# A change to a kernel

A Trainium2 kernel in raw Bass. Each change is traced through the code before it is run; then its result is given, and at the end why.

## The inputs

From the reference program:

~~~python
kernel_name = 'mk_seq_preln_d1_jaxref_r8_b95a69'
~~~

The reference program's inputs, by name, type and shape:

~~~text
L0_attn_x: float32 [4, 512, 128]
L0_attn_ln_g: float32 [128]
L0_attn_ln_b: float32 [128]
L0_attn_W_in: float32 [128, 512]
L0_attn_conv_w: float32 [256, 4]
L0_attn_conv_b: float32 [256]
L0_attn_W_xp: float32 [256, 40]
L0_attn_W_dt: float32 [8, 256]
L0_attn_b_dt: float32 [256]
L0_attn_A_log: float32 [256, 16]
L0_attn_D_param: float32 [256]
L0_attn_W_out: float32 [256, 128]
L0_attn_res_scale: float32 [1]
L0_ffn_t_emb: float32 [4, 128]
L0_ffn_sw1: float32 [128, 256]
L0_ffn_sb1: float32 [256]
L0_ffn_sw3: float32 [128, 256]
L0_ffn_sb3: float32 [256]
L0_ffn_sw2: float32 [256, 128]
L0_ffn_sb2: float32 [128]
L0_ffn_w1: float32 [8, 128, 128]
L0_ffn_b1: float32 [8, 128]
L0_ffn_w2: float32 [8, 128, 128]
L0_ffn_b2: float32 [8, 128]
~~~

## The kernel

This version passes the check below. Parts that the changes do not touch are left out, as marked.

~~~python
import concourse.bass as bass
from concourse import mybir
from contextlib import ExitStack
SEQS, T, D = 4, 512, 128
E, N, R, TAPS = 256, 16, 8, 4
HALF = 2
CH = T // 128
EXPERTS, CLASS = 8, T // 8
HID = 256
VECS = 2 + 5 * HALF + EXPERTS
VECS1 = 2 + 2 * HALF
EPS = 1e-5
# ... lines 13 to 74 stand in the diff
def classes_of(e):
    return [next(j for j in range(8) if experts_of(j)[k] == e) for k in range(2)]
def build(nc, x, ln_g, ln_b, W_in, conv_w, conv_b, W_xp, W_dt, b_dt, A_log, D_param, W_out, res_scale,
          sw1, sb1, sw3, sb3, sw2, sb2, w1, b1, w2, b2, route, out):
    f32, bf16 = mybir.dt.float32, mybir.dt.bfloat16
    ALU, ACT = mybir.AluOpType, mybir.ActivationFunctionType
    USES = bank_uses()
    bc_scratch = nc.dram_tensor("bc_scratch", (SEQS, N, 2, T), f32, kind="Internal").ap()
    with ExitStack() as ctx:
        def sb(name, shape, dt=f32):
            return ctx.enter_context(nc.sbuf_tensor(name, shape, dt))
        def ps(name, shape):
            return ctx.enter_context(nc.psum_tensor(name, shape, f32))
        def sem(name):
            return ctx.enter_context(nc.semaphore(name))
        ident = sb("ident", [128, 128])
        vec_rows, vec_rows2 = sb("vec_rows", [VECS1, 128]), sb("vec_rows2", [VECS - VECS1, 128])
        cols = sb("cols", [128, VECS])
        g_col, b_col = cols[:, 0:1], cols[:, 1:2]
        cb_col, dtb_col, d_col, sb1_col, sb3_col = (cols[:, 2 + 2 * i:4 + 2 * i] for i in range(5))
        b1_col = cols[:, 12:VECS]
        w_in = sb("w_in", [128, 2 * E])
        w_conv = sb("w_conv", [128, TAPS, E])
        xp_in = sb("xp_in", [128, HALF, R + 2 * N])
        w_xp = sb("w_xp", [128, HALF, ROWS])
        w_dt = sb("w_dt", [ROWS, E])
        a_log, a_exp, a_neg = sb("a_log", [128, HALF, N]), sb("a_exp", [128, HALF, N]), sb("a_neg", [128, HALF, N])
        w_out = sb("w_out", [128, HALF, D])
        rs_col = sb("rs_col", [128, 1])
        w_s1, w_s3, w_s2 = sb("w_s1", [128, HID]), sb("w_s3", [128, HID]), sb("w_s2", [128, HALF, D])
# ... lines 105 to 115 stand in the diff
        bexp, brelu, bln, bcor = (sb(n, [128, HALF, T]) for n in ("bexp", "brelu", "bln", "bcor"))
        dt, wdt = sb("dt", [128, 2, HALF, T]), sb("wdt", [128, 2, HALF, T])
        bcbc = sb("bcbc", [128, RING * STATES, 2, T])
        decay_sb = sb("decay_sb", [128, DECAYS - 2, T])
        drive = sb("drive", [128, DRIVES, HALF, T])
        h = sb("h", [128, 2, HALF, T])
        hc = sb("hc", [128, HCS, HALF, T])
        xn = hc[:, 0:2].rearrange("p r h t -> p (r h t)").rearrange("p (b c d) -> p b c d", b=SEQS, c=CH)
        yd, yg = sb("yd", [128, HALF, T]), sb("yg", [128, HALF, T])
        taps = yd[:, :, :].rearrange("p h t -> p (h t)").rearrange("p (e k) -> p e k", k=TAPS)
        w_e2 = yg[:, :, :].rearrange("p h t -> p (h t)").rearrange("p (e c) -> p e c", e=EXPERTS)
        x1, x1b = sb("x1", [128, CH, D]), sb("x1b", [128, CH, D])
        xn2, xT = sb("xn2", [128, CH, D]), sb("xT", [128, T])
        hs1, hs = sb("hs1", [128, HALF, T]), yd
        he = sb("he", [128, EXPERTS, 2 * CLASS])
        fo = hs1[:, 0]
        res = sb("res", [128, 2, CH, D])
        decay_ps = [ps(f"decay{i}", [128, T]) for i in range(2)]
        decay = [decay_sb[:, i, :] for i in range(DECAYS - 2)] + [bk[:, :] for bk in decay_ps]
        yacc = ps("yacc", [128, HALF, T])
        bank = [ps(f"bank{i}", [128, T]) for i in range(BANKS)]
        early = [yacc[:, 0, :], yacc[:, 1, :], decay_ps[1][:, :]]
        x_in = [sem(f"x_in{b}") for b in range(SEQS)]
        in_vecs, in_vecs2, in_w_in, in_w_mid, in_w_scan, in_w_ffn = (
            sem(n) for n in ("in_vecs", "in_vecs2", "in_w_in", "in_w_mid", "in_w_scan", "in_w_ffn"))
# ... lines 141 to 148 stand in the diff
        bcbc_in = [sem(f"bcbc_in{i}") for i in range(RING)]
        babs_ok, brelu_ok, bexp_ok, bln_ok = (sem(n) for n in ("babs_ok", "brelu_ok", "bexp_ok", "bln_ok"))
        bcor_ok, bcor2_ok, bsum_ok, dt_ok, wdt_ok = (sem(n) for n in ("bcor_ok", "bcor2_ok", "bsum_ok", "dt_ok", "wdt_ok"))
        filled = sem("filled")
        freed = [sem(f"freed{i}") for i in range(BANKS)]
        decay_ok, drive_ok, scan_ok, hc_ok, yacc_ok = (
            sem(n) for n in ("decay_ok", "drive_ok", "scan_ok", "hc_ok", "yacc_ok"))
        yd_ok, yg_ok, x1_ok, x1b_ok, xn2_ok, xT_ok = (sem(n) for n in ("yd_ok", "yg_ok", "x1_ok", "x1b_ok", "xn2_ok", "xT_ok"))
        hs1_ok, hs_ok, he_ok, fo_ok, res_ok = (sem(n) for n in ("hs1_ok", "hs_ok", "he_ok", "fo_ok", "res_ok"))
        stored = sem("stored")
        def tokens(v):
# ... lines 160 to 166 stand in the diff
                                 op=ALU.add).then_inc(bsum_ok, halves)
            elif s == "dt":
                eng.wait_ge(bln_ok, done)
                eng.wait_ge(bsum_ok, done)
                on.tensor_tensor(out=dt[:, b % 2, hfs], in0=bln[:, hfs, :], in1=brelu[:, hfs, :],
                                 op=ALU.add).then_inc(dt_ok, halves)
            else:
                eng.wait_ge(dt_ok, done)
                if b == 0:
# ... lines 176 to 188 stand in the diff
        @block.sync
        def _(sp):
            for b in range(SEQS):
                for jj in range(2):
                    sp.dma_start(xin[64 * jj:64 * jj + 64, b], tokens(x[b])[jj]).then_inc(x_in[b], 16)
                if b == 0:
                    sp.dma_start(w_in[:, :], W_in).then_inc(in_w_in, 16)
                    sp.dma_start(taps.rearrange("p e k -> p (e k)"),
# ... lines 197 to 219 left out
            for item in order("SP"):
# ... lines 221 to 232 left out
                if item[0] == "store":
                    b = item[1]
# ... lines 235 to 237 left out
            sp.wait_ge(stored, 32 * SEQS)
        @block.gpsimd
        def _(pool):
            chain, tt = [0], nc.gpsimd.tensor_tensor
            def link(ins):
                chain[0] += 1
                ins.then_inc(pool_chain, 1)
                pool.wait_ge(pool_chain, chain[0])
# ... lines 246 to 265 stand in the diff
                    pool.wait_ge(wdt_ok, 2 * (b + 1))
                if g % STATES == 0:
                    pool.wait_ge(bcbc_in[g // STATES % RING], 16 * (g // STATES // RING + 1))
                if g >= DRIVES:
                    pool.wait_ge(scan_ok, 2 * (g - DRIVES + 1))
                nc.gpsimd.tensor_tensor(out=drive[:, g % DRIVES], in0=wdt[:, b % 2],
                                        in1=bcbc[:, g % (RING * STATES), 0, :].unsqueeze(1).broadcast_to([128, HALF, T]),
                                        op=ALU.mult).then_inc(drive_ok, 1)
            for item in order("POOL"):
                s, b = item[0], item[1]
                if s == "unit":
                    g = N * b + item[2]
                    if g == 0:
                        pool.wait_ge(bcbc_in[0], 16)
                        for hf in range(HALF):
                            pool.wait_ge(wdt_ok, hf + 1)
                            nc.gpsimd.tensor_tensor(out=drive[:, 0, hf], in0=wdt[:, 0, hf], in1=bcbc[:, 0, 0, :],
                                                    op=ALU.mult).then_inc(drive_ok, 1)
                        for ahead in range(1, LEAD):
                            unit(ahead)
                    if g + LEAD < N * SEQS:
# ... lines 287 to 310 stand in the diff
                    if b >= 1:
                        pool.wait_ge(res_ok, b)
                    tt(out=x1b[:, :, :], in0=x1[:, :, :], in1=bias_tok[:, :, :], op=ALU.add).then_inc(x1b_ok, 1)
        @block.scalar
        def _(act):
            fn = nc.scalar.activation
# ... lines 317 to 320 left out
            def full(step, b):
                u = USES[step, b]
                act.wait_ge(filled, u + 1)
                return bank[u % BANKS], u % BANKS
            def log_exp():
                nc.scalar.preload_act_table_set("natural_log_exp_and_others")
            def decays(g):
                b, n = divmod(g, N)
                for hf in range(HALF):
# ... lines 330 to 336 left out
                    if r >= DECAYS:
                        act.wait_ge(scan_ok, r - DECAYS + 1)
                    fn(decay[r % DECAYS], dt[:, b % 2, hf, :], ACT.Exp,
                       scale=a_neg[:, hf, n:n + 1]).then_inc(decay_ok, 1)
            for item in order("ACT"):
                s, b = item[0], item[1]
                if s == "unit":
                    g = N * b + item[2]
                    if g == 0:
                        act.wait_ge(aneg_ok, 1)
                        for ahead in range(LEAD):
                            decays(ahead)
                    if g + LEAD < N * SEQS:
# ... lines 350 to 367 stand in the diff
                    act.wait_ge(xnT_ok, b + 1)
                    act.sem_inc(freed[k], 1)
                elif s in ("u0", "u1"):
                    m, k = full(s, b)
                    hf = int(s[1])
# ... lines 373 to 380 stand in the diff
                    m, k = full(s, b)
                    hf = int(s[1])
                    if b >= 2:
# ... lines 384 to 391 stand in the diff
                    act.wait_ge(small_ok, b + 1)
                    act.sem_inc(freed[k], 1)
                elif s in ("soft", "relu", "exp", "ln"):
                    for hfs in ([slice(0, 1), slice(1, 2)] if b == 0 else [slice(0, HALF)]):
                        halves, done = hfs.stop - hfs.start, 2 * b + hfs.stop
                        if s in ("soft", "relu"):
                            for hf in range(hfs.start, hfs.stop):
                                m, k = full(f"dt{hf}", b)
                                if b >= 1:
                                    act.wait_ge(bcor2_ok, 2 * b)
# ... lines 402 to 410 left out
                        if s in ("soft", "ln"):
                            act.wait_ge(bexp_ok, done)
                            fn(bln[:, hfs, :], bexp[:, hfs, :], ACT.Ln, bias=1.0).then_inc(bln_ok, halves)
                        if s == "soft":
                            act.wait_ge(brelu_ok, hfs.stop)
                            act.sem_inc(freed[k], 1)
                elif s == "tr2":
                    m, k = full(s, b)
                    fn(xT[:, :], m[:, :], ACT.Identity).then_inc(xT_ok, 1)
                    act.wait_ge(xT_ok, b + 1)
                    act.sem_inc(freed[k], 1)
                elif s in ("s0", "s1"):
# ... lines 423 to 430 stand in the diff
                    m, k = full(s, b)
                    for i in range(4):
# ... lines 433 to 440 stand in the diff
                    m, k = full(s, b)
                    fn(fo[:, :], m[:, :], ACT.Identity).then_inc(fo_ok, 1)
                    act.wait_ge(fo_ok, b + 1)
                    act.sem_inc(freed[k], 1)
        @block.tensor
        def _(pe):
            mm = nc.tensor.matmul
            def take(step, b):
                u = USES[step, b]
                if u >= BANKS:
                    pe.wait_ge(freed[u % BANKS], u // BANKS)
                return bank[u % BANKS]
            def accumulate(g):
# ... lines 454 to 457 left out
                for hf in range(HALF):
                    ins = mm(yacc[:, hf, :], ident[:, :], hc[:, g % HCS, hf], start=(n == 0), stop=(n == N - 1))
                ins.then_inc(yacc_ok, 1)
            for item in order("PE"):
                s, b = item[0], item[1]
                if s == "unit":
                    n = item[2]
                    g = N * b + n
                    if g == 0:
                        pe.wait_ge(xnT_ok, SEQS)
                    if n >= 1:
# ... lines 469 to 475 stand in the diff
                    pe.wait_ge(in_vecs, 16 * 4)
                    nc.tensor.transpose(take(s, b)[:, 0:VECS1], vec_rows[:, :], ident[0:VECS1, 0:VECS1]).then_inc(filled, 1)
                elif s == "cols2":
                    pe.wait_ge(in_vecs2, 16 * 4)
                    rows = VECS - VECS1
                    nc.tensor.transpose(take(s, b)[:, 0:rows], vec_rows2[:, :], ident[0:rows, 0:rows]).then_inc(filled, 1)
                elif s == "bias":
                    pe.wait_ge(in_w_ffn, 16 * 10)
                    m = take(s, b)
                    for c in range(CH):
# ... lines 486 to 513 stand in the diff
                        ins.then_inc(filled, 1)
                elif s in ("z0", "z1"):
                    m = take(s, b)
                    hf = int(s[1])
                    mm(m[:, :], w_in[:, E + hf * 128:E + (hf + 1) * 128], xnT[:, b, TAPS - 1:],
                       start=True, stop=True).then_inc(filled, 1)
                elif s == "xd":
                    m = take(s, b)
                    if b == 0:
                        pe.wait_ge(xpw_ok, 3 * HALF)
                    pe.wait_ge(u2_ok, 2 * (b + 1))
                    for hf in range(HALF):
                        ins = mm(m[0:ROWS, :], w_xp[:, hf, :], u2[:, b % 2, hf], start=(hf == 0), stop=(hf == 1))
# ... lines 527 to 535 left out
                elif s == "wo":
                    m = take(s, b)
                    pe.wait_ge(yg_ok, b + 1)
                    for c in range(CH):
                        for hf in range(HALF):
                            ins = mm(m[:, c * D:(c + 1) * D], yg[:, hf, c * 128:(c + 1) * 128], w_out[:, hf, :],
                                     start=(hf == 0), stop=(hf == 1))
                    ins.then_inc(filled, 1)
                elif s == "tr2":
                    m = take(s, b)
                    pe.wait_ge(xn2_ok, CH * (b + 1))
                    for c in range(CH):
                        ins = nc.tensor.transpose(m[:, c * 128:(c + 1) * 128], xn2[:, c, :], ident[:, :])
                    ins.then_inc(filled, 1)
                elif s in ("s0", "s1", "g0", "g1"):
                    m = take(s, b)
                    hf = int(s[1])
                    pe.wait_ge(xT_ok, b + 1)
                    w = w_s1 if s[0] == "s" else w_s3
                    mm(m[:, :], w[:, hf * 128:(hf + 1) * 128], xT[:, :], start=True, stop=True).then_inc(filled, 1)
                elif s in ("eu0", "eu1"):
                    m = take(s, b)
                    for i in range(4):
                        e = 4 * int(s[2]) + i
                        for k, j in enumerate(classes_of(e)):
                            ins = mm(m[:, i * 128 + k * CLASS:i * 128 + (k + 1) * CLASS], w_e1[:, e, :],
                                     xT[:, j * CLASS:(j + 1) * CLASS], start=True, stop=True)
                    ins.then_inc(filled, 1)
# ... lines 564 to 582 stand in the diff
                    for c in range(CH):
                        ins = nc.tensor.transpose(m[:, c * 128:(c + 1) * 128], fo[:, c * 128:(c + 1) * 128], ident[:, :])
                    ins.then_inc(filled, 1)
        @block.vector
        def _(dve):
            v = nc.vector
            def full(step, b):
                u = USES[step, b]
                dve.wait_ge(filled, u + 1)
                return bank[u % BANKS], u % BANKS
            def stats(src, stat, mv, stat_ok, mv_ok, b):
                for c in range(CH):
                    v.bn_stats(out=stat[:, b, c, :], in_=src[:, c, :]).then_inc(stat_ok, 1)
# ... lines 596 to 601 stand in the diff
                v.tensor_scalar(bcor[:, hfs, :], bexp[:, hfs, :], 1.0, 1.0, ALU.add, ALU.subtract).then_inc(bcor_ok, halves)
                dve.wait_ge(bcor_ok, done)
                v.tensor_tensor(out=bcor[:, hfs, :], in0=bexp[:, hfs, :], in1=bcor[:, hfs, :],
                                op=ALU.subtract).then_inc(bcor2_ok, halves)
            for item in order("DVE"):
                s, b = item[0], item[1]
                if s == "unit":
                    n = item[2]
                    g = N * b + n
                    if g > 0:
                        dve.wait_ge(drive_ok, drives(g))
                    for hf in range(HALF):
# ... lines 614 to 617 left out
                        v.tensor_tensor_scan(h[:, g % 2, hf, :], decay[r % DECAYS], drive[:, g % DRIVES, hf], 0.0,
                                             ALU.mult, ALU.add).then_inc(scan_ok, 1)
                    dve.wait_ge(scan_ok, 2 * g + 2)
                    if g % STATES == 0:
                        dve.wait_ge(bcbc_in[g // STATES % RING], 16 * (g // STATES // RING + 1))
                    if g == 0:
                        dve.wait_ge(early_ok, SEQS - 1)
                    if g >= HCS:
                        dve.wait_ge(yacc_ok, g - HCS + 1)
                    v.tensor_tensor(out=hc[:, g % HCS], in0=h[:, g % 2],
                                    in1=bcbc[:, g % (RING * STATES), 1, :].unsqueeze(1).broadcast_to([128, HALF, T]),
                                    op=ALU.mult).then_inc(hc_ok, 1)
# ... lines 630 to 684 stand in the diff
                    dve.wait_ge(bias_ok, 1)
                    dve.sem_inc(freed[k], 1)
                    v.tensor_scalar(w_e2h[:, :, :], w_e2, 0.5, None, ALU.mult).then_inc(e2h_ok, 1)
                elif s == "soft":
                    for hf in range(HALF):
# ... lines 690 to 710 stand in the diff
                    if b >= 1:
                        dve.wait_ge(xn2_ok, CH * b)
                        dve.wait_ge(x1b_ok, b)
                    v.scalar_tensor_tensor(out=x1[:, :, :].rearrange("p c d -> p (c d)"), in0=m[:, :], scalar=rs_col[:, :],
                                           in1=xin[:, b].rearrange("p c d -> p (c d)"),
                                           op0=ALU.mult, op1=ALU.add).then_inc(x1_ok, 1)
                    dve.wait_ge(x1_ok, b + 1)
# ... lines 718 to 723 stand in the diff
                    dve.wait_ge(hs1_ok, 2 * b + hf + 1)
                    v.scalar_tensor_tensor(out=hs[:, hf], in0=m[:, :], scalar=sb3_col[:, hf:hf + 1], in1=hs1[:, hf],
                                           op0=ALU.add, op1=ALU.mult).then_inc(hs_ok, 1)
                    dve.wait_ge(hs_ok, 2 * b + hf + 1)
                    dve.sem_inc(freed[k], 1)
                elif s == "bt":
                    m, k = full(s, b)
# ... lines 731 to 765 left out
~~~

## The check

Each version is built for the chip and then run in the instruction-level simulator with its race detector on. The run must end, and the outputs must be finite and agree with the reference within bounds. A version can fail by a data race, a semaphore race, a deadlock, NaN or inf, wrong values, a read of memory that it has not written, or a refusal by the build. The simulator fills memory that was never written with NaN and refuses most reads of bytes that still belong to an earlier tile. The race detector takes semaphore waits and drains, with what follows from them, as order. Queue order serves between TensorE's matmuls and transposes, except in the row-tile case below; on another engine it does not order a compute instruction's write after an earlier compute instruction's read, whatever the distance. It also counts as data races, when nothing orders them, two engines on one PSUM bank and 32-partition quadrant, reads included; two matmuls from different row tiles of one tiling mode into one bank and quadrant; and two Pool instructions in which different Q7 cores both read or both write the same 16 partitions, the cores being counted from each operand's start partition. A wait on an engine's compute instruction covers its earlier compute instructions. Most reads of SBUF or PSUM bytes last written under another tensor's name are refused, padding included.

## Change 1, to the kernel above

~~~diff
--- before.py
+++ after.py
@@ -13,62 +13,75 @@
 KEEP = T + TAPS - 1
 STATES = 2
 RING = 4
-WARM = 16
+WARM2 = 14
+WARM = 7
 DECAYS, DRIVES, HCS, BANKS = 8, 4, 3, 4
 LEAD = 2
 AHEAD = 6
 ROW_DT, ROWS = 2 * N, 2 * N + R
 FIRST = {
     "PE": [("warm", 0), ("cols", 0), ("tr1", 0), ("u0a", 0), ("u0b", 0), ("u1a", 0), ("u1b", 0), ("z0", 0), ("z1", 0),
-           ("xd", 0), ("tr1_1", 0), ("dt", 0), ("tr1_2", 0), ("tr1_3", 0)],
-    "ACT": [("cols", 0), ("xn", 0), ("tr1", 0), ("u0", 0), ("u1", 0), ("z0", 0), ("z1", 0), ("log_exp", 0), ("xd", 0),
+           ("xd", 0), ("tr1", 1), ("dt", 0), ("tr1", 2), ("tr1", 3)],
+    "ACT": [("cols", 0), ("tr1", 0), ("a_exp", 0), ("u0", 0), ("u1", 0), ("z0", 0), ("z1", 0), ("log_exp", 0), ("xd", 0),
             ("soft", 0)],
-    "DVE": [("ln1", 0), ("weights", 0), ("cols", 0), ("ln1", 1), ("ln1", 2), ("ln1", 3), ("xres", 0),
-            ("xn", 1), ("xn", 2), ("xn", 3), ("tr1_1", 0), ("tr1_2", 0), ("tr1_3", 0), ("soft", 0)],
-    "POOL": [("fac1", 0), ("fac1", 1)],
+    "DVE": [("ln1", 0), ("xn", 0), ("w_conv", 0), ("w_xp", 0), ("ln1", 1), ("ln1", 2), ("ln1", 3), ("a_neg", 0),
+            ("xn", 1), ("xn", 2), ("xn", 3), ("tr1", 1), ("tr1", 2), ("tr1", 3), ("soft", 0)],
+    "POOL": [("fac1", 0), ("fac1", 1), ("facr", 0)],
     "SP": [("bc_out", 0)],
 }
 EARLY = {
     "PE": {8: ["cols2"], 9: ["bias"]},
-    "DVE": {1: ["xres1"], 2: ["xres2"], 3: ["xres3"], 10: ["cols2"], 11: ["bias"]},
+    "DVE": {1: ["xres0"], 2: ["xres1"], 3: ["xres2"], 4: ["xres3"], 10: ["cols2"], 11: ["bias"]},
     "ACT": {}, "POOL": {}, "SP": {},
 }
 PROJ = {
-    "PE": {0: ["u0a"], 1: ["u0b"], 2: ["u1a"], 3: ["u1b"], 5: ["z0", "z1"], 6: ["xd"], 7: ["dt"]},
-    "ACT": {4: ["u0", "u1"], 6: ["z0", "z1"], 7: ["xd"], 8: ["relu", "exp"], 9: ["ln"]},
-    "DVE": {9: ["cor"]},
-    "POOL": {10: ["sum"], 11: ["dt"], 12: ["wdt"]},
-    "SP": {7: ["bc_out"]},
+    "PE": {0: ["u0a"], 1: ["u0b"], 2: ["u1a"], 3: ["u1b"], 4: ["z0", "z1"], 6: ["xd"], 7: ["dt"]},
+    "ACT": {6: ["u0", "u1", "z0", "z1", "log_exp"], 8: ["xd"], 9: ["relu", "exp"], 10: ["ln"], 11: ["one"]},
+    "DVE": {},
+    "POOL": {11: ["cor"], 12: ["sum", "dt"], 13: ["wdt"]},
+    "SP": {9: ["bc_out"]},
 }
 FFN = {
-    "PE": {0: ["y"], 4: ["wo"], 8: ["tr2"], 10: ["s0", "s1"], 11: ["g0", "g1"], 12: ["eu0", "eu1"], 13: ["fo0"],
-           14: ["fo1"], 15: ["fo2"], 20: ["bt"]},
-    "ACT": {9: ["tr2"], 11: ["s0", "s1"], 13: ["eu0", "eu1"], 16: ["fo"]},
-    "DVE": {0: ["y"], 5: ["wo"], 6: ["ln2"], 8: ["xn2"], 12: ["g0", "g1"], 21: ["bt"]},
-    "POOL": {1: ["gate"], 7: ["fac2"], 9: ["x1b"]},
-    "SP": {21: ["store"]},
+    "PE": {0: ["y"], 5: ["wo"], 9: ["tr2"], 10: ["s0", "s1"], 11: ["g0", "g1"], 12: ["eu0", "eu1"], 14: ["fo0"],
+           15: ["fo1"], 16: ["fo2"], 20: ["bt"]},
+    "ACT": {9: ["xn2"], 11: ["tr2"], 12: ["silu"], 13: ["s0", "s1"], 14: ["gelu"], 15: ["eu0", "eu1"], 16: ["log_exp"],
+            19: ["fo"]},
+    "DVE": {1: ["y"], 6: ["wo"], 7: ["ln2"], 13: ["g0", "g1"], 22: ["bt"]},
+    "POOL": {3: ["gate"], 9: ["fac2"], 10: ["x1b"]},
+    "SP": {23: ["store"]},
 }
-OPENS = {"cols": ["cols"], "cols2": ["cols2"], "bias": ["bias"], "tr1": ["tr1"], "u0a": ["u0"], "u1a": ["u1"], "z0": ["z0"], "z1": ["z1"],
-         "xd": ["xd"], "dt": ["dt0", "dt1"], "wo": ["wo"], "tr2": ["tr2"], "s0": ["s0"], "s1": ["s1"], "g0": ["g0"],
-         "g1": ["g1"], "eu0": ["eu0"], "eu1": ["eu1"], "fo0": ["fo"], "bt": ["bt"]}
+LATE = ("fo0", "fo1", "fo2", "fo", "bt", "store")
+LAST = {
+    "PE": [("y", 3), ("fo0", 2), ("fo1", 2), ("fo2", 2), ("wo", 3), ("bt", 2), ("warm", 3), ("tr2", 3), ("s0", 3), ("s1", 3),
+           ("eu0", 3), ("g0", 3), ("g1", 3), ("eu1", 3), ("fo0", 3), ("fo1", 3), ("fo2", 3), ("bt", 3)],
+    "ACT": [("fo", 2), ("silu", 3), ("tr2", 3), ("s0", 3), ("s1", 3), ("gelu", 3), ("eu0", 3), ("eu1", 3), ("fo", 3)],
+    "DVE": [("y", 3), ("gate", 3), ("wo", 3), ("ln2", 3), ("bt", 2), ("xn2", 3), ("g0", 3), ("g1", 3), ("bt", 3)],
+    "POOL": [("fac2", 3), ("x1b", 3)],
+    "SP": [("store", 2), ("store", 3)],
+}
+OPENS = {"u0a": ["u0"], "u1a": ["u1"], "dt": ["dt0", "dt1"], "fo0": ["fo"],
+         **{s: [s] for s in ("cols", "cols2", "bias", "tr1", "z0", "z1", "xd", "wo", "tr2", "s0", "s1", "g0", "g1", "eu0",
+                             "eu1", "bt")}}
 def order(engine):
+    last = SEQS - 1
     yield from FIRST[engine]
     for b in range(SEQS):
         for n in range(N):
             yield ("unit", b, n)
             if b == 0:
                 yield from ((s, 0) for s in EARLY[engine].get(n, []))
+            if b < last:
+                yield from ((s, b + 1) for s in PROJ[engine].get(n, []))
             if b > 1:
                 yield from ((s, b - 2) for s in FFN[engine].get(n + N, []))
             if b > 0:
-                yield from ((s, b - 1) for s in FFN[engine].get(n, []))
-            if b < SEQS - 1:
-                yield from ((s, b + 1) for s in PROJ[engine].get(n, []))
-    for n in range(2 * N):
-        yield from ((s, SEQS - 2) for s in FFN[engine].get(n + N, []))
-        yield from ((s, SEQS - 1) for s in FFN[engine].get(n, []))
+                yield from ((s, b - 1) for s in FFN[engine].get(n, []) if b < last or s not in LATE)
+    for n in range(N, 2 * N):
+        yield from ((s, last - 1) for s in FFN[engine].get(n, []) if s not in LATE)
+    yield from LAST[engine]
 def bank_uses():
-    names = [(name, item[1]) for item in order("PE") if item[0] in OPENS for name in OPENS[item[0]]]
+    names = [(name, item[1]) for item in order("PE")
+             if item[0] in OPENS and (item[0] != "tr1" or item[1] == 0) for name in OPENS[item[0]]]
     return {name: u for u, name in enumerate(names)}
 def experts_of(j):
     return [(11 * j + 7919 * k) % EXPERTS for k in range(2)]
@@ -105,11 +118,13 @@
         w_e1, w_e2h = sb("w_e1", [128, EXPERTS, 128]), sb("w_e2h", [128, EXPERTS, 128])
         bias_rows, route_sb = sb("bias_rows", [EXPERTS + 1, D]), sb("route_sb", [EXPERTS + 1, CH, 128])
         bias_tok = sb("bias_tok", [128, CH, D])
-        k_eps, k_mhalf, k_one, k_mone = (sb(n, [128, SEQS, CH]) for n in ("k_eps", "k_mhalf", "k_one", "k_mone"))
+        minus_one = sb("minus_one", [128, 1])
+        k_mhalf, k_one = sb("k_mhalf", [128, SEQS, CH]), sb("k_one", [128, SEQS, CH])
         xin = sb("xin", [128, SEQS, CH, D])
         stat1, stat2 = sb("stat1", [128, SEQS, CH, 6]), sb("stat2", [128, SEQS, CH, 6])
         mv1, mv2 = sb("mv1", [128, SEQS, CH, 2]), sb("mv2", [128, SEQS, CH, 2])
-        tiny = sb("tiny", [128, 16, SEQS, CH])
+        both, inv1, scale_r, shift_r, nmean2, inv2, shift2 = (
+            sb(n, [128, SEQS, CH]) for n in ("both", "inv1", "scale_r", "shift_r", "nmean2", "inv2", "shift2"))
         xnT = sb("xnT", [128, SEQS, KEEP])
         u2, gz = sb("u2", [128, 2, HALF, T]), sb("gz", [128, 2, HALF, T])
         small = sb("small", [ROWS, 2, T])
@@ -141,8 +156,9 @@
         const_ok, pad_ok, conv_ok, xpw_ok = (sem(n) for n in ("const_ok", "pad_ok", "conv_ok", "xpw_ok"))
         a_ok, aneg_ok, e2h_ok, bias_ok, cols_ok = (sem(n) for n in ("a_ok", "aneg_ok", "e2h_ok", "bias_ok", "cols_ok"))
         cols2_ok, early_ok, warm_ok = (sem(n) for n in ("cols2_ok", "early_ok", "warm_ok"))
-        stat1_ok, mv1_ok, fac1_ok, facr_ok, stat2_ok, mv2_ok, fac2_ok = (
-            sem(n) for n in ("stat1_ok", "mv1_ok", "fac1_ok", "facr_ok", "stat2_ok", "mv2_ok", "fac2_ok"))
+        stat1_ok, mv1_ok, fac1_ok, facr_ok, stat2_ok, mv2_ok, fac2_ok, var1_ok, var2_ok, one_ok = (
+            sem(n) for n in ("stat1_ok", "mv1_ok", "fac1_ok", "facr_ok", "stat2_ok", "mv2_ok", "fac2_ok", "var1_ok",
+                             "var2_ok", "one_ok"))
         pool_chain = sem("pool_chain")
         xn_ok, xres_ok, xnT_ok, u2_ok, gz_ok = (sem(n) for n in ("xn_ok", "xres_ok", "xnT_ok", "u2_ok", "gz_ok"))
         small_ok, bc_out = sem("small_ok"), sem("bc_out")
@@ -160,7 +176,11 @@
             return v.rearrange("(i c jj) d -> jj i c d", c=CH, jj=2)
         def softplus_end(eng, on, s, b, hfs=slice(0, HALF)):
             halves, done = hfs.stop - hfs.start, 2 * b + hfs.stop
-            if s == "sum":
+            if s == "cor":
+                eng.wait_ge(one_ok, b)
+                on.tensor_tensor(out=bcor[:, hfs, :], in0=bexp[:, hfs, :], in1=bcor[:, hfs, :],
+                                 op=ALU.subtract).then_inc(bcor2_ok, halves)
+            elif s == "sum":
                 eng.wait_ge(bcor2_ok, done)
                 eng.wait_ge(brelu_ok, done)
                 on.tensor_tensor(out=brelu[:, hfs, :], in0=brelu[:, hfs, :], in1=bcor[:, hfs, :],
@@ -176,13 +196,15 @@
                     eng.wait_ge(u2_ok, 2)
                 on.tensor_tensor(out=wdt[:, b % 2, hfs], in0=dt[:, b % 2, hfs], in1=u2[:, b % 2, hfs],
                                  op=ALU.mult).then_inc(wdt_ok, halves)
+        def y_of(b):
+            return yd if b < SEQS - 1 else brelu
         def gate(eng, on, b):
             eng.wait_ge(yd_ok, 2 * (b + 1))
             if b == 0:
                 eng.wait_ge(e2h_ok, 1)
             if b >= 1:
                 eng.wait_ge(x1_ok, b)
-            on.tensor_tensor(out=yg[:, :, :], in0=yd[:, :, :], in1=gz[:, b % 2], op=ALU.mult).then_inc(yg_ok, 1)
+            on.tensor_tensor(out=yg[:, :, :], in0=y_of(b)[:, :, :], in1=gz[:, b % 2], op=ALU.mult).then_inc(yg_ok, 1)
         def drives(g):
             return g + 2
         block = ctx.enter_context(nc.Block())
@@ -246,20 +268,13 @@
             pool.dma_start(xp_in[:, :, :], W_xp.rearrange("(h p) r -> p h r", p=128)).then_inc(in_w_mid, 16)
             pool.dma_start(w_dt[ROW_DT:ROWS, :], W_dt).then_inc(in_w_mid, 16)
             pool.dma_start(a_log[:, :, :], A_log.rearrange("(h p) n -> p h n", p=128)).then_inc(in_w_scan, 16)
-            nc.gpsimd.memset(k_eps[:, :, :], EPS)
             nc.gpsimd.memset(k_mhalf[:, :, :], -0.5)
             nc.gpsimd.memset(k_one[:, :, :], 1.0)
-            nc.gpsimd.memset(k_mone[:, :, :], -1.0)
+            nc.gpsimd.memset(minus_one[:, :], -1.0)
             link(nc.gpsimd.memset(ident[:, :], 0.0))
             nc.gpsimd.affine_select(out=ident[:, :], in_=ident[:, :], compare_op=ALU.not_equal, fill=1.0, base=0,
                                     pattern=[[-1, 128]], channel_multiplier=1).then_inc(const_ok, 1)
             nc.gpsimd.memset(xnT[:, :, 0:TAPS - 1], 0.0).then_inc(pad_ok, 1)
-            def factors(mv, seqs, k):
-                f = [tiny[:, k + i, seqs, :] for i in range(8)]
-                link(tt(out=f[0], in0=mv[:, seqs, :, 1], in1=k_eps[:, seqs, :], op=ALU.add))
-                link(tt(out=f[1], in0=f[0], in1=k_mhalf[:, seqs, :], op=ALU.pow))
-                link(tt(out=f[2], in0=mv[:, seqs, :, 0], in1=k_mone[:, seqs, :], op=ALU.mult))
-                return f
             def unit(g):
                 b, n = divmod(g, N)
                 if n == 0:
@@ -287,24 +302,24 @@
                         unit(g + LEAD)
                 elif s == "fac1":
                     seqs = slice(0, 1) if b == 0 else slice(1, SEQS)
-                    pool.wait_ge(mv1_ok, CH if b == 0 else CH * SEQS)
-                    f = factors(mv1, seqs, 0)
-                    link(tt(out=f[3], in0=f[1], in1=f[1], op=ALU.mult))
-                    link(tt(out=f[4], in0=f[3], in1=mv1[:, seqs, :, 1], op=ALU.mult))
-                    link(tt(out=f[5], in0=f[4], in1=k_eps[:, seqs, :], op=ALU.add))
-                    link(tt(out=f[6], in0=f[5], in1=k_mhalf[:, seqs, :], op=ALU.pow))
-                    link(tt(out=f[7], in0=f[6], in1=f[1], op=ALU.mult))
-                    tt(out=tiny[:, 12, seqs, :], in0=f[7], in1=f[2], op=ALU.mult).then_inc(fac1_ok, 1)
-                    tt(out=tiny[:, 13, seqs, :], in0=f[1], in1=k_one[:, seqs, :], op=ALU.add)
-                    tt(out=tiny[:, 14, seqs, :], in0=f[1], in1=f[2], op=ALU.mult).then_inc(facr_ok, 1)
-                elif s in ("sum", "dt", "wdt") and b > 0:
+                    pool.wait_ge(var1_ok, 2 * seqs.stop)
+                    tt(out=both[:, seqs, :], in0=both[:, seqs, :], in1=k_mhalf[:, seqs, :], op=ALU.pow).then_inc(fac1_ok, 1)
+                elif s == "facr":
+                    link(tt(out=inv1[:, :, :], in0=inv1[:, :, :], in1=k_mhalf[:, :, :], op=ALU.pow))
+                    tt(out=scale_r[:, :, :], in0=inv1[:, :, :], in1=k_one[:, :, :], op=ALU.add)
+                    tt(out=shift_r[:, :, :], in0=inv1[:, :, :], in1=mv1[:, :, :, 0], op=ALU.mult).then_inc(facr_ok, 1)
+                elif s in ("cor", "sum", "dt", "wdt"):
                     softplus_end(pool, nc.gpsimd, s, b)
-                elif s == "gate" and b < SEQS - 1:
+                elif s == "gate":
                     gate(pool, nc.gpsimd, b)
                 elif s == "fac2":
-                    pool.wait_ge(mv2_ok, CH * (b + 1))
-                    f = factors(mv2, slice(b, b + 1), 8)
-                    tt(out=f[3], in0=f[1], in1=f[2], op=ALU.mult).then_inc(fac2_ok, 1)
+                    pool.wait_ge(var2_ok, 2 * (b + 1))
+                    raised = tt(out=inv2[:, b, :], in0=inv2[:, b, :], in1=k_mhalf[:, b, :], op=ALU.pow)
+                    if b == SEQS - 1:
+                        raised.then_inc(fac2_ok, 1)
+                    else:
+                        link(raised)
+                        tt(out=shift2[:, b, :], in0=inv2[:, b, :], in1=nmean2[:, b, :], op=ALU.mult).then_inc(fac2_ok, 1)
                 elif s == "x1b":
                     if b == 0:
                         pool.wait_ge(bias_ok, 1)
@@ -350,18 +365,32 @@
                         decays(g + LEAD)
                 elif s == "log_exp":
                     log_exp()
+                elif s == "silu":
+                    nc.scalar.preload_act_table_set("silu_and_others")
+                elif s == "gelu":
+                    nc.scalar.preload_act_table_set("gelu_and_others")
                 elif s == "cols":
+                    m, k = full(s, b)
+                    fn(cols[:, 0:VECS1], m[:, 0:VECS1], ACT.Identity).then_inc(cols_ok, 1)
+                    act.wait_ge(cols_ok, 1)
+                    act.sem_inc(freed[k], 1)
+                elif s == "a_exp":
                     act.wait_ge(in_w_scan, 16)
                     fn(a_exp[:, :, :], a_log[:, :, :], ACT.Exp).then_inc(a_ok, 1)
-                elif s == "xn":
-                    act.wait_ge(fac1_ok, 1)
-                    for c in range(CH):
-                        ins = fn(xn[:, b, c, :], xin[:, b, c, :], ACT.Identity,
-                                 scale=tiny[:, 7, b, c:c + 1], bias=tiny[:, 12, b, c:c + 1])
-                    ins.then_inc(xn_ok, 1)
+                elif s == "xn2":
+                    act.wait_ge(fac2_ok, b + 1)
+                    if b >= 1:
+                        act.wait_ge(xT_ok, b)
+                    for c in range(CH):
+                        fn(xn2[:, c, :], x1[:, c, :], ACT.Identity, scale=inv2[:, b, c:c + 1],
+                           bias=shift2[:, b, c:c + 1]).then_inc(xn2_ok, 1)
+                elif s == "one":
+                    act.wait_ge(bsum_ok, 2 * b)
+                    fn(bcor[:, :, :], bexp[:, :, :], ACT.Identity, bias=1.0).then_inc(bcor_ok, 2)
+                    act.wait_ge(bcor_ok, 2 * (b + 1))
+                    fn(bcor[:, :, :], bcor[:, :, :], ACT.Identity, bias=minus_one[:, :]).then_inc(one_ok, 1)
                 elif s == "tr1":
                     m, k = full("tr1", b)
-                    act.wait_ge(cols_ok, 1)
                     fn(xnT[:, b, TAPS - 1:].rearrange("p (i j) -> p j i", j=8),
                        m[:, :].rearrange("p (j i) -> p j i", j=8), ACT.Identity,
                        scale=g_col, bias=b_col).then_inc(xnT_ok, 1)
@@ -373,8 +402,6 @@
                     if b >= 2:
                         act.wait_ge(yd_ok, 2 * (b - 1))
                     fn(u2[:, b % 2, hf], m[:, :], ACT.Silu, bias=cb_col[:, hf:hf + 1]).then_inc(u2_ok, 1)
-                    if b > 0 and hf == 1:
-                        log_exp()
                     act.wait_ge(u2_ok, 2 * b + hf + 1)
                     act.sem_inc(freed[k], 1)
                 elif s in ("z0", "z1"):
@@ -384,8 +411,6 @@
                         act.wait_ge(yg_ok, b - 1)
                     fn(gz[:, b % 2, hf].rearrange("p (j i) -> p j i", j=8),
                        m[:, :].rearrange("p (i j) -> p j i", j=8), ACT.Silu).then_inc(freed[k], 1)
-                    if b > 0 and hf == 1:
-                        log_exp()
                 elif s == "xd":
                     m, k = full(s, b)
                     fn(small[:, b % 2], m[0:ROWS, :], ACT.Identity).then_inc(small_ok, 1)
@@ -423,8 +448,6 @@
                     m, k = full(s, b)
                     hf = int(s[1])
                     fn(hs1[:, hf], m[:, :], ACT.Silu, bias=sb1_col[:, hf:hf + 1]).then_inc(hs1_ok, 1)
-                    if hf == 1 and b < SEQS - 1:
-                        log_exp()
                     act.wait_ge(hs1_ok, 2 * b + hf + 1)
                     act.sem_inc(freed[k], 1)
                 elif s in ("eu0", "eu1"):
@@ -433,8 +456,6 @@
                         e = 4 * int(s[2]) + i
                         ins = fn(he[:, e, :], m[:, i * 128:(i + 1) * 128], ACT.Gelu, bias=b1_col[:, e:e + 1])
                     ins.then_inc(he_ok, 1)
-                    if s == "eu1" and b < SEQS - 1:
-                        log_exp()
                     act.wait_ge(he_ok, 2 * b + int(s[2]) + 1)
                     act.sem_inc(freed[k], 1)
                 elif s == "fo":
@@ -469,7 +490,9 @@
                         accumulate(g - 1)
                 elif s == "warm":
                     pe.wait_ge(const_ok, 1)
-                    for i in range(WARM):
+                    if b > 0:
+                        pe.wait_ge(scan_ok, 2 * N * SEQS)
+                    for i in range(WARM if b == 0 else WARM2):
                         ins = mm(decay_ps[0][:, 0:128], ident[:, :], ident[:, :], start=True, stop=True)
                     ins.then_inc(warm_ok, 1)
                 elif s == "cols":
@@ -486,28 +509,21 @@
                         ins = mm(m[:, c * D:(c + 1) * D], route_sb[:, c, :], bias_rows[:, :], start=True, stop=True)
                     ins.then_inc(filled, 1)
                 elif s == "tr1":
-                    m = take(s, b)
-                    if b == 0:
-                        pe.wait_ge(const_ok, 1)
+                    m = take(s, b) if b == 0 else early[b - 1]
                     pe.wait_ge(xn_ok, b + 1)
                     for c in range(CH):
                         ins = nc.tensor.transpose(m[:, c * 128:(c + 1) * 128], xn[:, b, c, :], ident[:, :])
-                    ins.then_inc(filled, 1)
-                elif s in ("tr1_1", "tr1_2", "tr1_3"):
-                    q = int(s[4:])
-                    pe.wait_ge(xn_ok, q + 1)
-                    for c in range(CH):
-                        ins = nc.tensor.transpose(early[q - 1][:, c * 128:(c + 1) * 128], xn[:, q, c, :], ident[:, :])
-                    ins.then_inc(early_ok, 1)
+                    ins.then_inc(filled if b == 0 else early_ok, 1)
                 elif s in ("u0a", "u0b", "u1a", "u1b"):
                     hf = int(s[1])
                     m = take(s[:2], b) if s[2] == "a" else bank[USES[s[:2], b] % BANKS]
                     if s == "u0a":
                         if b == 0:
-                            pe.wait_ge(conv_ok, 1)
                             pe.wait_ge(pad_ok, 1)
                         pe.wait_ge(xnT_ok, b + 1)
                     for k in ((0, 1) if s[2] == "a" else (2, 3)):
+                        if b == 0 and hf == 0:
+                            pe.wait_ge(conv_ok, k + 1)
                         ins = mm(m[:, :], w_conv[:, k, hf * 128:(hf + 1) * 128], xnT[:, b, k:k + T],
                                  start=(k == 0), stop=(k == TAPS - 1))
                     if s[2] == "b":
@@ -564,19 +580,20 @@
                 elif s == "fo0":
                     m = take("fo", b)
                     pe.wait_ge(hs_ok, 2 * (b + 1))
-                    mm(m[:, :], w_s2[:, 0, :], hs[:, 0], start=True, stop=False)
-                elif s == "fo1":
+                    for hf in range(HALF):
+                        mm(m[:, :], w_s2[:, hf, :], hs[:, hf], start=(hf == 0), stop=False)
+                elif s in ("fo1", "fo2"):
                     m = bank[USES["fo", b] % BANKS]
-                    pe.wait_ge(he_ok, 2 * (b + 1))
+                    part = int(s[2])
+                    pe.wait_ge(he_ok, 2 * b + part)
                     if b == 0:
                         pe.wait_ge(e2h_ok, 1)
-                    for e in range(EXPERTS):
+                    for e in range(4 * part - 4, 4 * part):
                         for k, j in enumerate(classes_of(e)):
-                            mm(m[:, j * CLASS:(j + 1) * CLASS], w_e2h[:, e, :],
-                               he[:, e, k * CLASS:(k + 1) * CLASS], start=False, stop=False)
-                elif s == "fo2":
-                    m = bank[USES["fo", b] % BANKS]
-                    mm(m[:, :], w_s2[:, 1, :], hs[:, 1], start=False, stop=True).then_inc(filled, 1)
+                            ins = mm(m[:, j * CLASS:(j + 1) * CLASS], w_e2h[:, e, :], he[:, e, k * CLASS:(k + 1) * CLASS],
+                                     start=False, stop=(e == EXPERTS - 1 and k == 1))
+                    if s == "fo2":
+                        ins.then_inc(filled, 1)
                 elif s == "bt":
                     m = take(s, b)
                     pe.wait_ge(fo_ok, b + 1)
@@ -596,6 +613,7 @@
                 for c in range(CH):
                     dve.wait_ge(stat_ok, CH * b + c + 1)
                     v.bn_aggr(out=mv[:, b, c, :], in_=stat[:, b, c, :]).then_inc(mv_ok, 1)
+                dve.wait_ge(mv_ok, CH * (b + 1))
             def correction(b, hfs=slice(0, HALF)):
                 halves, done = hfs.stop - hfs.start, 2 * b + hfs.stop
                 dve.wait_ge(bexp_ok, done)
@@ -630,55 +648,52 @@
                 elif s == "ln1":
                     dve.wait_ge(x_in[b], 32)
                     stats(xin[:, b], stat1, mv1, stat1_ok, mv1_ok, b)
-                elif s == "weights":
+                    v.tensor_scalar(both[:, b, :], mv1[:, b, :, 1], 1.0 + EPS, EPS * EPS, ALU.mult, ALU.add).then_inc(var1_ok, 1)
+                    v.tensor_scalar(inv1[:, b, :], mv1[:, b, :, 1], EPS, None, ALU.add).then_inc(var1_ok, 1)
+                elif s == "w_conv":
                     dve.wait_ge(in_w_in, 32)
                     for k in range(TAPS):
-                        ins = v.tensor_tensor(out=w_conv[:, k, :], in0=w_in[:, 0:E], in1=taps[:, :, k], op=ALU.mult)
-                    ins.then_inc(conv_ok, 1)
+                        v.tensor_tensor(out=w_conv[:, k, :], in0=w_in[:, 0:E], in1=taps[:, :, k],
+                                        op=ALU.mult).then_inc(conv_ok, 1)
+                elif s == "w_xp":
                     dve.wait_ge(in_w_mid, 32)
                     for hf in range(HALF):
                         rows = w_xp[:, hf, 0:ROW_DT].rearrange("p (n k) -> p n k", k=2)
                         v.tensor_copy(rows[:, :, 0], xp_in[:, hf, R:R + N]).then_inc(xpw_ok, 1)
                         v.tensor_copy(rows[:, :, 1], xp_in[:, hf, R + N:R + 2 * N]).then_inc(xpw_ok, 1)
                         v.tensor_copy(w_xp[:, hf, ROW_DT:ROWS], xp_in[:, hf, 0:R]).then_inc(xpw_ok, 1)
+                elif s == "a_neg":
                     dve.wait_ge(a_ok, 1)
                     v.tensor_scalar(a_neg[:, :, :], a_exp[:, :, :], -1.0, None, ALU.mult).then_inc(aneg_ok, 1)
-                elif s == "cols":
-                    m, k = full(s, b)
-                    v.tensor_copy(cols[:, 0:VECS1], m[:, 0:VECS1]).then_inc(cols_ok, 1)
-                    dve.wait_ge(cols_ok, 1)
-                    dve.sem_inc(freed[k], 1)
                 elif s == "cols2":
                     m, k = full(s, b)
                     v.tensor_copy(cols[:, VECS1:VECS], m[:, 0:VECS - VECS1]).then_inc(cols2_ok, 1)
                     dve.wait_ge(cols2_ok, 1)
                     dve.sem_inc(freed[k], 1)
                 elif s == "xn":
-                    dve.wait_ge(fac1_ok, 2)
-                    for c in range(CH):
-                        ins = v.tensor_scalar(xn[:, b, c, :], xin[:, b, c, :], tiny[:, 7, b, c:c + 1],
-                                              tiny[:, 12, b, c:c + 1], ALU.mult, ALU.add)
+                    dve.wait_ge(fac1_ok, min(b, 1) + 1)
+                    for c in range(CH):
+                        ins = v.tensor_scalar(xn[:, b, c, :], xin[:, b, c, :], mv1[:, b, c, 0:1], both[:, b, c:c + 1],
+                                              ALU.subtract, ALU.mult)
                     ins.then_inc(xn_ok, 1)
-                elif s in ("tr1_1", "tr1_2", "tr1_3"):
+                elif s == "tr1":
+                    dve.wait_ge(cols_ok, 1)
+                    dve.wait_ge(early_ok, b)
+                    v.tensor_scalar(xnT[:, b, TAPS - 1:].rearrange("p (i j) -> p j i", j=8),
+                                    early[b - 1].rearrange("p (j i) -> p j i", j=8), g_col, b_col,
+                                    ALU.mult, ALU.add).then_inc(xnT_ok, 1)
+                elif s in ("xres0", "xres1", "xres2", "xres3"):
                     q = int(s[4:])
-                    dve.wait_ge(early_ok, q)
-                    v.tensor_scalar(xnT[:, q, TAPS - 1:].rearrange("p (i j) -> p j i", j=8),
-                                    early[q - 1].rearrange("p (j i) -> p j i", j=8), g_col, b_col,
-                                    ALU.mult, ALU.add).then_inc(xnT_ok, 1)
-                elif s in ("xres", "xres1", "xres2", "xres3"):
-                    q = int(s[4:] or 0)
-                    dve.wait_ge(facr_ok, min(q, 1) + 1)
-                    dve.wait_ge(xn_ok, q + 1)
-                    for c in range(CH):
-                        v.tensor_scalar(xin[:, q, c, :], xin[:, q, c, :], tiny[:, 13, q, c:c + 1],
-                                        tiny[:, 14, q, c:c + 1], ALU.mult, ALU.add).then_inc(xres_ok, 1)
+                    dve.wait_ge(facr_ok, 1)
+                    for c in range(CH):
+                        v.tensor_scalar(xin[:, q, c, :], xin[:, q, c, :], scale_r[:, q, c:c + 1], shift_r[:, q, c:c + 1],
+                                        ALU.mult, ALU.subtract).then_inc(xres_ok, 1)
                 elif s == "xn2":
                     dve.wait_ge(fac2_ok, b + 1)
-                    if b >= 1:
-                        dve.wait_ge(xT_ok, b)
-                    for c in range(CH):
-                        v.tensor_scalar(xn2[:, c, :], x1[:, c, :], tiny[:, 9, b, c:c + 1],
-                                        tiny[:, 11, b, c:c + 1], ALU.mult, ALU.add).then_inc(xn2_ok, 1)
+                    dve.wait_ge(xT_ok, b)
+                    for c in range(CH):
+                        v.tensor_scalar(xn2[:, c, :], x1[:, c, :], mv2[:, b, c, 0:1], inv2[:, b, c:c + 1],
+                                        ALU.subtract, ALU.mult).then_inc(xn2_ok, 1)
                 elif s == "bias":
                     m, k = full(s, b)
                     v.tensor_copy(bias_tok[:, :, :].rearrange("p c d -> p (c d)"), m[:, :]).then_inc(bias_ok, 1)
@@ -690,21 +705,18 @@
                         correction(b, slice(hf, hf + 1))
                         for step in ("sum", "dt", "wdt"):
                             softplus_end(dve, v, step, b, slice(hf, hf + 1))
-                elif s == "cor":
-                    dve.wait_ge(bsum_ok, 2 * b)
-                    correction(b)
                 elif s == "y":
                     dve.wait_ge(yacc_ok, N * (b + 1))
                     if b >= 1:
                         dve.wait_ge(yg_ok, b)
                     for hf in range(HALF):
-                        v.scalar_tensor_tensor(out=yd[:, hf].rearrange("p (j i) -> p j i", j=8),
+                        v.scalar_tensor_tensor(out=y_of(b)[:, hf].rearrange("p (j i) -> p j i", j=8),
                                                in0=u2[:, b % 2, hf].rearrange("p (i j) -> p j i", j=8),
                                                scalar=d_col[:, hf:hf + 1],
                                                in1=yacc[:, hf, :].rearrange("p (i j) -> p j i", j=8),
                                                op0=ALU.mult, op1=ALU.add).then_inc(yd_ok, 1)
-                    if b == SEQS - 1:
-                        gate(dve, v, b)
+                elif s == "gate":
+                    gate(dve, v, b)
                 elif s == "wo":
                     m, k = full(s, b)
                     dve.wait_ge(xres_ok, CH * (b + 1))
@@ -718,6 +730,8 @@
                     dve.sem_inc(freed[k], 1)
                 elif s == "ln2":
                     stats(x1, stat2, mv2, stat2_ok, mv2_ok, b)
+                    v.tensor_scalar(inv2[:, b, :], mv2[:, b, :, 1], EPS, None, ALU.add).then_inc(var2_ok, 1)
+                    v.tensor_scalar(nmean2[:, b, :], mv2[:, b, :, 0], -1.0, None, ALU.mult).then_inc(var2_ok, 1)
                 elif s in ("g0", "g1"):
                     m, k = full(s, b)
                     hf = int(s[1])
~~~

### Trace

1. Diff, in order.
- Schedule tables: WARM 7, WARM2 14, new FIRST/EARLY/PROJ/FFN, new LATE and LAST, `order`, `bank_uses`.
- Buffers: `tiny`, `k_eps`, `k_mone` go; `minus_one`, `both`, `inv1`, `scale_r`, `shift_r`, `nmean2`, `inv2`, `shift2` come. Semaphores `var1_ok`, `var2_ok`, `one_ok` come.
- Softplus "cor" on Pool, "one" on ACT. `y_of(3)` is `brelu`.
- Pool factors shortened. ACT gets `cols`, `a_exp`, `xn2` and table preloads.
- PE: second warm, tr1 merged, conv waits per tap, fo0/fo1/fo2 regrouped.
- DVE: ln1/ln2 add variance steps, weights split, `xres` loses a wait, `xn2` only for 3.

2. Does the algebra hold? The old factor is inv·(var·inv²+eps)^-½ with inv=(var+eps)^-½. It equals (var(1+eps)+eps²)^-½, which is `both` after pow. xn is (x−mean)·both. The residual is x·(1+inv1) − inv1·mean, as `ALU.mult, ALU.subtract` gives. `xn2` on ACT uses inv2 and inv2·(−mean), and on DVE (x−mean)·inv2. The values agree.

3. Are the new factors ordered? `stats` now ends with `dve.wait_ge(mv_ok, CH * (b + 1))`, so the variance steps read finished mv. Two `var1_ok` increments per sequence make 2 for b=0 and 8 for all. `fac1` waits `2 * seqs.stop` = 2, then 8. `facr` has no wait of its own, but follows the wait for 8 on the same queue; its pow is linked before both readers. `fac2` waits 2(b+1), and links the pow before `shift2` for b<3. All printed reads have writers.

4. `xres` drops `wait_ge(xn_ok, q + 1)`, yet overwrites `xin` that DVE's `xn` reads. Queue order does not order that write. xres0 runs after unit 1; unit 0 has `dve.wait_ge(early_ok, SEQS - 1)`. Those three increments come from PE transposes that follow `pe.wait_ge(xn_ok, b + 1)` up to 4, so all four `xn` have finished. The same wait protects `xn`, which aliases `hc[:, 0:2]`.

5. First phase. PE tr1(0) needs xn_ok 1; const_ok is taken by warm. ACT copies `cols` and waits cols_ok before tr1 uses g_col; DVE tr1 waits cols_ok itself. xnT_ok: ACT's is first, because PE tr1(1) follows xd, which needs u2 from ACT after tr1(0). conv_ok reaches 4, and u0a/u0b wait 1,2 and 3,4; u1 follows on the same queue. DVE `a_neg` waits for ACT `a_exp`, which depends only on PE tr1(0) and a load. No cycle.

6. Softplus for b≥1. ACT runs relu, exp at 9, ln at 10 (waits bexp_ok 2b+2), one at 11. "one" waits bsum_ok 2b, so the sum of b−1 has read `bcor`. bcor_ok goes to 2(b+1), is waited for, then `minus_one` is added. `minus_one` was memset by Pool before fac1, whose increment leads to ACT through DVE and PE. Pool "cor" waits one_ok b (values 1, 2, 3), and increments bcor2_ok by 2; "sum" waits for 2(b+1). The next exp overwrites bexp only after relu's printed wait on bcor2_ok. Pool emits wdt at 13, ahead of unit 14, which starts the next sequence's drives.

7. Bank order. A steady period opens u0,u1,z0,z1,bt,wo,xd,dt0,dt1,tr2,s0,s1,g0,g1,eu0,eu1,fo. bt at n=4 needs u0's bank, freed by ACT at 6. ACT unit 6 waits for scans through g=4, for which DVE needs only early accumulates that PE has passed. dt1 needs bt's bank, freed by DVE at n=6. s0 at n=10 needs xT from ACT 11, whose decays(13) need scan 9. eu0 at 12 needs ACT 13, with scan 11. fo0 at 14 needs g0 freed by DVE 13. z1 needs fo freed by ACT at n=3. Each chain reaches backwards in unit number, so no cycle shows.

8. Does `filled` count match opening order? fo opens at 14 and fills at 16, i.e. n=0 of the next unit, after u0a but before u0b fills u0. The order therefore holds. In LAST, fo0, fo1, fo2 are adjacent. tr1 for b≥1 uses early_ok and is excluded by `bank_uses`.

9. hs is yd. For b<3, y(b) overwrites it after yacc_ok 16(b+1). That accumulate follows fo0(b−1) on PE, which now reads both hs halves at n=14. PE completes in order, as the Trainium skill's TensorE page states. For b=3 fo0(2) comes after y(3), but y(3) writes `brelu`. brelu's last readers (dt for 3) precede wdt, drives and scans, hence yacc_ok 64. g0(3) writes yd only after its PE fill, later than fo0(2). This suspicion ends with the buffer swap doing its job.

10. LAST: fo(2) uses g0's bank, wo(3) g1's, bt(2) eu0's, tr2 eu1's, s0 fo's, s1 wo's, eu0 bt's, g0 tr2's, g1 s0's, eu1 s1's, fo eu0's, bt g0's. ACT fo(2), DVE wo(3) and bt(2) run before the steps needing them. Pool x1b(3) waits res_ok 3, from DVE bt(2) ahead of xn2. wo(3) waits xn2_ok 12 (ACT) and x1b_ok 3. No cycle.

11. fo aliases hs1[:,0]: s0(3) follows bt(2) on PE, so ACT's `full` covers the read. fo(3) follows hs_ok 8 through PE. he: he_ok 2b+part admits experts 0–3, then 4–7; ACT's next eu0 is covered by the PE fill, which follows fo2.

12. Does the fo accumulation survive the new stop flags? `start=(hf == 0)` covers the whole bank, experts then add on every class column, and only the last 64 columns carry stop. The Trainium skill's PSUM page says last_mm has no observable effect, so the sums stand; a builder's view of it is not shown.

13. Second warm writes decay_ps[0] after scan_ok 128, the total of scans, so DVE's bank reads have ended. Preloading "silu_and_others" rests on a set name that the Trainium skill does not list. Activation loads are placed before use, so ordering of Exp around gelu costs only time. SP bc_out at 9 precedes unit 10; the loading lines are left out.

14. gz and u2: z(3) at unit (2,6) waits yg_ok 2, from gate(1) at (2,3); u0(b) waits yd_ok 2(b−1). DVE gate(3) waits yd_ok 8 and x1_ok 3, covering yg's readers. These hold.

15. No fault was found. The riskiest new access is y(3) into `brelu` with hs still live in yd, closed by the yacc_ok 64 chain; next is `xres`, closed by early_ok 3. Residual doubt lies in the table set name, the stop flags and the omitted SP lines. A pass is forecast.

Verdict before the run: it passes the check (chance of passing: 80 in 100).

### Result

The version passed the check.

## Why change 1 passed

A near version failed with a data race:

~~~text
RaceCondition: Single-core race (core 0)
WRITE(yd) without proper synchronization with prior op READ(yd) which is PE instruction #354, but this WRITE is only synchronized with PE instructions through #353.
Prior Instruction I-1552 :  PE Matmult wait:S[hs_ok]>=6 out=[dt.float32@bank0_set:[[512, 128], [1, 512]]] in=[dt.float32@yd_set:[[1024, 128], [1, 512]], dt.float32@w_s2_set:[[256, 128], [1, 128]]] start_tensor_calc=True stop_tensor_calc=False tile_size=(128, 128) tile_position=(0, 0) 
[cut]
~~~

From that version to this one:

~~~diff
--- before.py
+++ after.py
@@ -197,4 +197,6 @@
                 on.tensor_tensor(out=wdt[:, b % 2, hfs], in0=dt[:, b % 2, hfs], in1=u2[:, b % 2, hfs],
                                  op=ALU.mult).then_inc(wdt_ok, halves)
+        def y_of(b):
+            return yd if b < SEQS - 1 else brelu
         def gate(eng, on, b):
             eng.wait_ge(yd_ok, 2 * (b + 1))
@@ -203,5 +205,5 @@
             if b >= 1:
                 eng.wait_ge(x1_ok, b)
-            on.tensor_tensor(out=yg[:, :, :], in0=yd[:, :, :], in1=gz[:, b % 2], op=ALU.mult).then_inc(yg_ok, 1)
+            on.tensor_tensor(out=yg[:, :, :], in0=y_of(b)[:, :, :], in1=gz[:, b % 2], op=ALU.mult).then_inc(yg_ok, 1)
         def drives(g):
             return g + 2
@@ -709,5 +711,5 @@
                         dve.wait_ge(yg_ok, b)
                     for hf in range(HALF):
-                        v.scalar_tensor_tensor(out=yd[:, hf].rearrange("p (j i) -> p j i", j=8),
+                        v.scalar_tensor_tensor(out=y_of(b)[:, hf].rearrange("p (j i) -> p j i", j=8),
                                                in0=u2[:, b % 2, hf].rearrange("p (i j) -> p j i", j=8),
                                                scalar=d_col[:, hf:hf + 1],
~~~

The weakest place is `y(3)` in the tail. `hs` is `yd`, and `LAST["PE"]` puts `("y", 3)` before `("fo0", 2)`. DVE's `y(3)` waits for `yacc_ok` 64, which the final accumulate gives. That covers PE only up to that accumulate; `fo0(2)`, which reads `hs`, is issued after it.

The line that keeps it right is `return yd if b < SEQS - 1 else brelu`, used by both `y` and `gate`. In the near version both used `yd`. Its message fits exactly: PE instruction #354 waits for `hs_ok` >= 6, the value of `2 * (b + 1)` at b=2, reads `yd` with `w_s2`, and the write is synchronized only through #353.

The new target is free. The last reader of `brelu` from the softplus is `dt` for sequence 3. After it come `wdt`, drives, scans, `hc` and accumulates, so `yacc_ok` 64 covers it. The next write to `yd` is `g0(3)`, behind a PE fill issued after `fo0(2)`. The Trainium skill's TensorE page says matmuls complete in program order. For b<3, `fo0(b-1)` at slot 14 precedes that sequence's last accumulate.

The deciding rule, that a wait covers only earlier PE instructions, comes from the check's statement and the message.

The trace in hindsight. The forecast was right. Step 9 decided it and names the same pair as the near run. Step 12 is false where it says "only the last 64 columns carry stop": the flag falls on e=7, k=1, and `(11 * j + 7919) % 8` equals 7 at j=0, so columns 0 to 63 carry it. Its conclusion about the sums does not rest on that. Step 7 uses values of `r` whose lines are left out; steps 13 and 15 leave one table set name and the SP lines open. Step 8 says "n=0 of the next unit" where it is n=0 of the next sequence; its order of fills holds. The pass shows that the build and simulator accept the stop flags, set names and SP order; it settles nothing about the chip.

To carry over. When a schedule moves a matmul past the point that a wait covers, check each buffer it reads under an alias, such as `hs` for `yd`, against the next write to that buffer on another engine, in the tail as well as in the steady loop.
